# Ordering of the landmark, Toeplitz and pseudo-inverse work on the tensor engine, and the schedule of the value-output matmuls

A Trainium2 kernel in raw Bass, reviewed for correctness before it was run.

## The reference

~~~python
import numpy as np
import jax
import jax.numpy as jnp
def _softmax(x, axis=-1):
    return jax.nn.softmax(x, axis=axis)
def _gelu(x):
    return jax.nn.gelu(x, approximate=True)
def _silu(x):
    return jax.nn.silu(x)
def _sigmoid(x):
    return jax.nn.sigmoid(x)
def _layernorm(x, axis=-1, eps=1e-05):
    m = jnp.mean(x, axis=axis, keepdims=True)
    v = jnp.var(x, axis=axis, keepdims=True)
    return (x - m) / jnp.sqrt(v + eps)
def _scatter_add(tgt, idx, src, axis=0):
    return tgt.at[idx].add(src)
def _segment_sum(src, seg, n):
    return jax.ops.segment_sum(src, seg, n)
kernel_name = 'mk_sandwich_d1_jaxref_r8_96b4a2'
def setup_inputs(seed: int=0):
    np.random.seed(seed)
    _w = jnp.asarray
    def _L0_attn_setup():
        import jax, jax.numpy as jnp
        import numpy as np
        HEADS, DIM_HEAD, LANDMARKS, PINV_ITERS = (8, 64, 32, 6)
        WQK_DIM = 32
        CONV_K = 33
        def moore_penrose_pinv(x, iters):
            I = jnp.eye(x.shape[-1], dtype=x.dtype)
            abs_x = jnp.abs(x)
            scale = jnp.max(abs_x.sum(-1)) * jnp.max(abs_x.sum(-2))
            z = jnp.swapaxes(x, -1, -2) / scale
            for _ in range(iters):
                xz = x @ z
                z = 0.25 * z @ (13 * I - xz @ (15 * I - xz @ (7 * I - xz)))
            return z
        def nystrom_attention(x, qkv_w, out_w, out_b, conv_w):
            b, n, d = x.shape
            h, dh, m = (HEADS, DIM_HEAD, LANDMARKS)
            scale = dh ** (-0.5)
            qkv = x @ qkv_w
            q, k, v = jnp.split(qkv, 3, axis=-1)
            split = lambda t: t.reshape(b, n, h, dh).transpose(0, 2, 1, 3)
            q, k, v = (split(q) * scale, split(k), split(v))
            l = n // m
            q_l = q.reshape(b, h, m, l, dh).mean(axis=3)
            k_l = k.reshape(b, h, m, l, dh).mean(axis=3)
            attn1 = jax.nn.softmax(jnp.einsum('bhid,bhjd->bhij', q, k_l), axis=-1)
            attn2 = jax.nn.softmax(jnp.einsum('bhid,bhjd->bhij', q_l, k_l), axis=-1)
            attn3 = jax.nn.softmax(jnp.einsum('bhid,bhjd->bhij', q_l, k), axis=-1)
            attn2_inv = moore_penrose_pinv(attn2, PINV_ITERS)
            out = attn1 @ (attn2_inv @ (attn3 @ v))
            pad = CONV_K // 2
            res = jax.lax.conv_general_dilated(v, conv_w, window_strides=(1, 1), padding=((pad, pad), (0, 0)), dimension_numbers=('NCHW', 'OIHW', 'NCHW'), feature_group_count=h)
            out = out + res
            out = out.transpose(0, 2, 1, 3).reshape(b, n, h * dh)
            return out @ out_w + out_b
        def _reference_tuple_inner(dense, adj_rows, adj_cols, adj_vals, wq, wk, wv_w, wv_b, qkv_w, out_w, out_b, conv_w):
            b, n, d = dense.shape
            xg = nystrom_attention(dense, qkv_w, out_w, out_b, conv_w)
            enc = xg[0] + dense
            q = enc @ wq
            k = enc @ wk
            scores = jnp.einsum('bid,bjd->bij', q, k) / jnp.sqrt(jnp.float32(WQK_DIM))
            data = scores[0]
            contrib = adj_vals * data[adj_rows, adj_cols]
            A_raw = jax.ops.segment_sum(contrib, adj_rows, num_segments=n)
            alpha = jax.nn.softmax(A_raw)
            value = dense @ wv_w + wv_b
            xl = alpha[:, None] * value
            wei = jax.nn.sigmoid(-xl)
            sw = wei * wei
            xo = xl * 2 * sw + 2 * enc * (1 - sw)
            return (xo, A_raw)
        key = jax.random.key(seed)
        ks = jax.random.split(key, 12)
        n, d, E = (1024, 128, 16384)
        inner = HEADS * DIM_HEAD
        s = lambda fan: (1.0 / np.sqrt(fan)).astype(np.float32) if isinstance(fan, np.ndarray) else np.float32(1.0 / np.sqrt(fan))
        return {'dense': jax.random.normal(ks[0], (1, n, d), jnp.float32), 'adj_rows': jax.random.randint(ks[1], (E,), 0, n), 'adj_cols': jax.random.randint(ks[2], (E,), 0, n), 'adj_vals': jax.random.uniform(ks[3], (E,), jnp.float32), 'wq': jax.random.normal(ks[4], (d, WQK_DIM), jnp.float32) * s(d), 'wk': jax.random.normal(ks[5], (d, WQK_DIM), jnp.float32) * s(d), 'wv_w': jax.random.normal(ks[6], (d, d), jnp.float32) * s(d), 'wv_b': jnp.zeros((d,), jnp.float32), 'qkv_w': jax.random.normal(ks[7], (d, 3 * inner), jnp.float32) * s(d), 'out_w': jax.random.normal(ks[8], (inner, d), jnp.float32) * s(inner), 'out_b': jnp.zeros((d,), jnp.float32), 'conv_w': jax.random.normal(ks[9], (HEADS, 1, CONV_K, 1), jnp.float32) * s(CONV_K)}
    _L0_attn_in = _L0_attn_setup()
    def _L0_ffn_setup():
        import jax, jax.numpy as jnp
        import numpy as np
        TOP_K = 2
        key = jax.random.key(seed)
        ks = jax.random.split(key, 6)
        B, S, H, F, E = (4, 256, 128, 512, 8)
        x = jax.random.normal(ks[0], (B, S, H), dtype=jnp.float32)
        gate_w = jax.random.normal(ks[1], (E, H), dtype=jnp.float32) * 0.02
        W1 = jax.random.normal(ks[2], (E, H, F), dtype=jnp.float32) * (1.0 / np.sqrt(H))
        b1 = jnp.zeros((E, F), dtype=jnp.float32)
        W2 = jax.random.normal(ks[3], (E, F, H), dtype=jnp.float32) * (1.0 / np.sqrt(F))
        b2 = jnp.zeros((E, H), dtype=jnp.float32)
        sW1 = jax.random.normal(ks[4], (H, F), dtype=jnp.float32) * (1.0 / np.sqrt(H))
        sb1 = jnp.zeros((F,), dtype=jnp.float32)
        sW2 = jax.random.normal(ks[5], (F, H), dtype=jnp.float32) * (1.0 / np.sqrt(F))
        sb2 = jnp.zeros((H,), dtype=jnp.float32)
        return {'x': x, 'gate_w': gate_w, 'W1': W1, 'b1': b1, 'W2': W2, 'b2': b2, 'sW1': sW1, 'sb1': sb1, 'sW2': sW2, 'sb2': sb2}
    _L0_ffn_in = _L0_ffn_setup()
    _d = {'L0_attn_dense': _L0_attn_in['dense'], 'L0_attn_adj_rows': _L0_attn_in['adj_rows'], 'L0_attn_adj_cols': _L0_attn_in['adj_cols'], 'L0_attn_adj_vals': _L0_attn_in['adj_vals'], 'L0_attn_wq': _L0_attn_in['wq'], 'L0_attn_wk': _L0_attn_in['wk'], 'L0_attn_wv_w': _L0_attn_in['wv_w'], 'L0_attn_wv_b': _L0_attn_in['wv_b'], 'L0_attn_qkv_w': _L0_attn_in['qkv_w'], 'L0_attn_out_w': _L0_attn_in['out_w'], 'L0_attn_out_b': _L0_attn_in['out_b'], 'L0_attn_conv_w': _L0_attn_in['conv_w'], 'L0_ffn_gate_w': _L0_ffn_in['gate_w'], 'L0_ffn_W1': _L0_ffn_in['W1'], 'L0_ffn_b1': _L0_ffn_in['b1'], 'L0_ffn_W2': _L0_ffn_in['W2'], 'L0_ffn_b2': _L0_ffn_in['b2'], 'L0_ffn_sW1': _L0_ffn_in['sW1'], 'L0_ffn_sb1': _L0_ffn_in['sb1'], 'L0_ffn_sW2': _L0_ffn_in['sW2'], 'L0_ffn_sb2': _L0_ffn_in['sb2']}
    _x0 = _d['L0_attn_dense']
    _d['L0_attn_dense'] = jax.random.normal(jax.random.fold_in(jax.random.key(seed), 1), (4, 1024, 128), dtype=_x0.dtype)
    del _x0
    return _d
def reference(L0_attn_dense, L0_attn_adj_rows, L0_attn_adj_cols, L0_attn_adj_vals, L0_attn_wq, L0_attn_wk, L0_attn_wv_w, L0_attn_wv_b, L0_attn_qkv_w, L0_attn_out_w, L0_attn_out_b, L0_attn_conv_w, L0_ffn_gate_w, L0_ffn_W1, L0_ffn_b1, L0_ffn_W2, L0_ffn_b2, L0_ffn_sW1, L0_ffn_sb1, L0_ffn_sW2, L0_ffn_sb2):
    def _L0_attn_ref(dense, adj_rows, adj_cols, adj_vals, wq, wk, wv_w, wv_b, qkv_w, out_w, out_b, conv_w):
        import jax, jax.numpy as jnp
        import numpy as np
        HEADS, DIM_HEAD, LANDMARKS, PINV_ITERS = (8, 64, 32, 6)
        WQK_DIM = 32
        CONV_K = 33
        def moore_penrose_pinv(x, iters):
            I = jnp.eye(x.shape[-1], dtype=x.dtype)
            abs_x = jnp.abs(x)
            scale = jnp.max(abs_x.sum(-1)) * jnp.max(abs_x.sum(-2))
            z = jnp.swapaxes(x, -1, -2) / scale
            for _ in range(iters):
                xz = x @ z
                z = 0.25 * z @ (13 * I - xz @ (15 * I - xz @ (7 * I - xz)))
            return z
        def nystrom_attention(x, qkv_w, out_w, out_b, conv_w):
            b, n, d = x.shape
            h, dh, m = (HEADS, DIM_HEAD, LANDMARKS)
            scale = dh ** (-0.5)
            qkv = x @ qkv_w
            q, k, v = jnp.split(qkv, 3, axis=-1)
            split = lambda t: t.reshape(b, n, h, dh).transpose(0, 2, 1, 3)
            q, k, v = (split(q) * scale, split(k), split(v))
            l = n // m
            q_l = q.reshape(b, h, m, l, dh).mean(axis=3)
            k_l = k.reshape(b, h, m, l, dh).mean(axis=3)
            attn1 = jax.nn.softmax(jnp.einsum('bhid,bhjd->bhij', q, k_l), axis=-1)
            attn2 = jax.nn.softmax(jnp.einsum('bhid,bhjd->bhij', q_l, k_l), axis=-1)
            attn3 = jax.nn.softmax(jnp.einsum('bhid,bhjd->bhij', q_l, k), axis=-1)
            attn2_inv = moore_penrose_pinv(attn2, PINV_ITERS)
            out = attn1 @ (attn2_inv @ (attn3 @ v))
            pad = CONV_K // 2
            res = jax.lax.conv_general_dilated(v, conv_w, window_strides=(1, 1), padding=((pad, pad), (0, 0)), dimension_numbers=('NCHW', 'OIHW', 'NCHW'), feature_group_count=h)
            out = out + res
            out = out.transpose(0, 2, 1, 3).reshape(b, n, h * dh)
            return out @ out_w + out_b
        def _reference_tuple_inner(dense, adj_rows, adj_cols, adj_vals, wq, wk, wv_w, wv_b, qkv_w, out_w, out_b, conv_w):
            b, n, d = dense.shape
            xg = nystrom_attention(dense, qkv_w, out_w, out_b, conv_w)
            enc = xg[0] + dense
            q = enc @ wq
            k = enc @ wk
            scores = jnp.einsum('bid,bjd->bij', q, k) / jnp.sqrt(jnp.float32(WQK_DIM))
            data = scores[0]
            contrib = adj_vals * data[adj_rows, adj_cols]
            A_raw = jax.ops.segment_sum(contrib, adj_rows, num_segments=n)
            alpha = jax.nn.softmax(A_raw)
            value = dense @ wv_w + wv_b
            xl = alpha[:, None] * value
            wei = jax.nn.sigmoid(-xl)
            sw = wei * wei
            xo = xl * 2 * sw + 2 * enc * (1 - sw)
            return (xo, A_raw)
        return _reference_tuple_inner(dense, adj_rows, adj_cols, adj_vals, wq, wk, wv_w, wv_b, qkv_w, out_w, out_b, conv_w)[0]
    def _L0_ffn_ref(x, gate_w, W1, b1, W2, b2, sW1, sb1, sW2, sb2):
        import jax, jax.numpy as jnp
        import numpy as np
        TOP_K = 2
        B, S, H = x.shape
        E = gate_w.shape[0]
        x_flat = x.reshape(-1, H)
        logits = x_flat @ gate_w.T
        probs = jax.nn.softmax(logits.astype(jnp.float32), axis=-1)
        top_w, sel = jax.lax.top_k(probs, TOP_K)
        top_w = top_w / jnp.sum(top_w, axis=-1, keepdims=True)
        combine = jnp.sum(jax.nn.one_hot(sel, E, dtype=top_w.dtype) * top_w[..., None], axis=1)
        combine = combine.astype(x.dtype)
        h = jax.nn.gelu(jnp.einsum('th,ehf->tef', x_flat, W1) + b1[None], approximate=False)
        y = jnp.einsum('tef,efh->teh', h, W2) + b2[None]
        out = jnp.einsum('teh,te->th', y, combine)
        sh = jax.nn.gelu(x_flat @ sW1 + sb1, approximate=False)
        out = out + sh @ sW2 + sb2
        return out.reshape(B, S, H)
    x = L0_attn_dense
    x = x + _layernorm(_L0_attn_ref(_layernorm(x, axis=-1), L0_attn_adj_rows, L0_attn_adj_cols, L0_attn_adj_vals, L0_attn_wq, L0_attn_wk, L0_attn_wv_w, L0_attn_wv_b, L0_attn_qkv_w, L0_attn_out_w, L0_attn_out_b, L0_attn_conv_w), axis=-1)
    x = x + _layernorm(_L0_ffn_ref(_layernorm(x, axis=-1), L0_ffn_gate_w, L0_ffn_W1, L0_ffn_b1, L0_ffn_W2, L0_ffn_b2, L0_ffn_sW1, L0_ffn_sb1, L0_ffn_sW2, L0_ffn_sb2), axis=-1)
    return x
_drawn_inputs = setup_inputs
def setup_inputs(seed=0):
    import zlib
    import numpy as np
    out = dict(_drawn_inputs(seed))
    spreads = {'L0_attn_wv_b': (0.0, 0.8),
     'L0_attn_out_b': (0.0, 0.1),
     'L0_ffn_b1': (0.0, 0.291),
     'L0_ffn_b2': (0.0, 0.1),
     'L0_ffn_sb1': (0.0, 0.1),
     'L0_ffn_sb2': (0.0, 0.1)}
    factors = {'L0_attn_adj_vals': 8.0, 'L0_attn_wq': 7.019, 'L0_attn_wk': 5.353, 'L0_attn_wv_w': 7.263}
    for name, (base, spread) in spreads.items():
        noise = np.random.default_rng([zlib.crc32(name.encode()), seed]).standard_normal(out[name].shape)
        drawn = base * np.exp(spread * noise) if base else spread * noise
        out[name] = jnp.asarray(drawn.astype(out[name].dtype))
    for name, factor in factors.items():
        out[name] = (out[name] * factor).astype(out[name].dtype)
    return out
~~~

## The kernel before

This version failed with a data race:

~~~text
PsumBankConflict: PSUM bank conflict (core 0): PE WRITE(PS) and the earlier Activation READ(PS) both use PSUM bank 1, partitions 0-31, and nothing orders them: the earlier instruction is Activation instruction #24 and engine PE is only synchronized with Activation instructions through #22. Two engines may not access one 2048-byte PSUM bank within the same 32-partition quadrant at the same time, reads included and whether or not their bytes overlap (here partitions 0-127 on Activation and 0-127 on PE): the bank is one single-ported RAM per partition and the hardware does not arbitrate. On trn2 the NEFF runs to completion and NRT reports TRAINIUM_NC_ERROR_TYPE_PSUM_COLLISION (NRT_EXEC_COMPLETED_WITH_ERR, code 1004), a colliding read can return corrupted data and a colliding Activation or DVE write is mostly dropped; measured for every pairing of a PE write, an Activation read or write and a DVE read or write in one block, clean across quadrants and across banks. Order the two with a semaphore wait, or put them on different banks. (neuron-cc's scheduler fences such pairs, in a pass concourse does not run; Tile serializes the accesses to each PSUM bank.)
Prior Instruction I-1148 : ACT TensorCopy out=[dt.float32@Gq_90_set+256:[[512, 128], [1, 256]]] in=[dt.float32@PS_set+768:[[4096, 128], [1, 256]]]  update:S[g_copied]++1
[cut]
~~~

Parts that the change does not touch are left out, as marked.

~~~python
from contextlib import ExitStack
import concourse.bass as bass
from concourse import mybir
ALU = mybir.AluOpType
ACT = mybir.ActivationFunctionType
AX = mybir.AxisListType.X
RED = bass.bass_isa.ReduceOp
F32, F32R, BF16 = mybir.dt.float32, mybir.dt.float32r, mybir.dt.bfloat16
I32, U32 = mybir.dt.int32, mybir.dt.uint32
P = 128
EPS = 1e-5
LANDMARKS, PINV_ITERS, HEADS = 32, 6, 8
def spread(ap, axis, n):
    shape = list(ap.shape)
    shape[axis] = n
    return ap.broadcast_to(shape)
class Chain:
    def __init__(self, eng, sem, base=0):
        self.eng, self.sem, self.base, self.n = eng, sem, base, 0
    def mark(self, ins):
        self.n += 1
        return ins.then_inc(self.sem, 1)
# ... lines 23 to 36 left out
def after(eng, sem, value):
    if not isinstance(value, int) or value > 0:
        eng.wait_ge(sem, value)
def over_chunks(eng, chunks, body):
    body(0, 0, True, False)
    with eng.Fori(0, (chunks - 2) // 2) as i:
        body(i * 2 + 1, 1, False, False)
        body(i * 2 + 2, 0, False, False)
    body(chunks - 1, 1, False, True)
def sandwich_kernel(nc, dense, rows, cols, vals, wq, wk, wv_w, wv_b, qkv_w, out_w, out_b, conv_w,
                    gate_w, W1, b1, W2, b2, sW1, sb1, sW2, sb2, out):
    B, N, D = dense.shape
    QK = wq.shape[1]
    E, _, F = W1.shape
    H, TAPS = HEADS, conv_w.shape[2]
    DH = qkv_w.shape[1] // 3 // H
    LM = LANDMARKS
    TB = N // P
    NT = B * TB
    FC = F // P
    K9 = E + 1
    CH = 4
    CW = CH * P
    WIN = P - (TAPS - 1)
    NWIN = -(-N // WIN)
    PAD = (TAPS - 1) // 2
    EC = rows.shape[0] // P
    G = H * LM // P
    assert D == P and DH == 64 and LM == 32 and G == 2 and F == CW and B * LM == P and H == 8
    LOG_N = N.bit_length() - 1
    assert N == 1 << LOG_N
    scores_dram = nc.dram_tensor("scores", (N * N, 1), F32)
    taps_dram = nc.dram_tensor("taps", (H, WIN + P - 1), F32)
    NTAP = WIN + P - 1
    with ExitStack() as ctx:
# ... lines 72 to 85 left out
        X = own("X", [P, NT, P], F32)
# ... lines 87 to 102 left out
        NCOL = B2 + E
# ... lines 104 to 106 left out
        o = base1
        YT, o = at("YT", [P, H, NWIN * WIN], F32, o)
        A1, o = at("A1", [P, TB, H * LM], F32, o)
        A1T, o = at("A1T", [P, G, N], F32, o)
# ... lines 111 to 118 left out
        VO, o = at("VO", [P, H, P], F32, o)
        toep, o = at("toep", [P, H, WIN], F32, o)
        band, _ = at("band", [P, H, WIN], F32, base1)
        flip, _ = at("flip", [P, P], F32, base1 + 4 * H * WIN)
        xw, o = at("xw", [P, NWIN, P], F32, o)
        qkT, o = at("qkT", [P, 2, N], F32, o)
# ... lines 125 to 170 left out
        ghl, o = at("ghl", [P, 2, FC, 2, CW], F32R, o)
        x2hl, o = at("x2hl", [P, 2, 2, CW], F32R, o)
        x2T, o = at("x2T", [P, CW], F32, o)
        cb, o = at("cb", [P, 2, CW], F32, o)
        acc, o = at("acc", [P, 2, CW], F32, o)
        prod, _ = at("prod", [P, 2, CW], F32, xg_at)
        x1, o = at("x1", [P, 2, CH, P], F32, o)
        xl, o = at("xl", [P, CH, P], F32, o)
        sw, o = at("sw", [P, CH, P], F32, o)
        yy, o = at("yy", [P, CH, P], F32, o)
        fin, o = at("fin", [P, CH, P], F32, o)
        st6, o = at("st6", [P, CH, 6], F32, o)
        mv4, o = at("mv4", [P, 2 * CH, 2], F32, o)
        newton, o = at("newton", [P, 4, 2 * CH], F32, o)
        guess, o = at("guess", [P, 2 * CH], I32, o)
        logit, o = at("logit", [P, CH, E], F32, o)
        top, o = at("top", [P, CH, 8], F32, o)
        topi, o = at("topi", [P, CH, 8], U32, o)
        topf, o = at("topf", [P, CH, 8], F32, o)
        gap, o = at("gap", [P, CH], F32, o)
        share, o = at("share", [P, 3, CH], F32, o)
        hot, o = at("hot", [P, 2, CH, E], F32, o)
        comb, o = at("comb", [P, CH, E], F32, o)
        c16, o = at("c16", [P, CH, 2 * E], F32R, o)
        cT_r, o = at("cT_r", [2 * E, 2, CW], F32R, o)
        assert o <= 229344, o
        PS = ctx.enter_context(nc.psum_tensor("PS", [P, 8, 512], F32))
        names = """x_loaded0 x_loaded1 x_loaded2 x_loaded3 win_zeroed win_loaded qkvw_loaded wo_loaded taps_loaded rows_in_loaded edges_loaded
            small_loaded taps_padded taps_stored band_loaded toep_in_psum toep_copied ident_made pool_step dve_step act_step
            cI_made Xn_ready win_ready xT_in_psum xT_copied cols_in_psum cols_copied wT_in_psum wT_copied
            vo_in_psum vo_copied lm_summed ql_in_psum ql_copied lscores_in_psum lscores_read A2_exped A2_ready
            xbd_ready xbdT_in_psum colsum_in_psum landstats_ready landstats_max z_ready g_in_psum g_copied
            l3_in_psum l3_max l3_exped l1_in_psum l1_shifted l1_exped l1_ready conv_in_psum conv_copied
            e3T_in_psum e3T_copied a1T_in_psum a1T_copied tT_in_psum tT_copied u_in_psum u_copied
            pinv_p_in_psum pT_copied pinv_t_ready pinv_t2_in_psum pinv_z_in_psum pinv_z_ready zT_copied
            n_in_psum n_copied xg_in_psum xgT_ready encT_ready qk_in_psum qk_copied scores_in_psum
            scores_copied scores_stored0 scores_stored1 xgtok_in_psum xgtok_copied idx_ready gathered_all onehot_ready
            rhs3_ready araw_in_psum araw_max araw_maxed alpha_neg alpha_exped alpha_summed alpha_ready wqk_padded
            value_in_psum value_ready enc_ready wstage_loaded0 wstage_loaded1 w_high w_low
            xl_ready th_done sw_ready mixed mix_normed x1_ready fin_normed x2_ready x2T_in_psum x2T_copied x2_split logits_in_psum gap_ready share_ready
            c16_ready cT_in_psum cT_copied h_in_psum gelu_done0 gelu_done1 gelu_done2 gelu_done3
            high_done0 high_done1 high_done2 high_done3 low_done0 low_done1 low_done2 low_done3 cb_in_psum cb_copied
            y_in_psum y_used prod_added acc_ready accT_in_psum fin_ready out_stored var_ready std_ready eps_made""".split()
        s = {n: ctx.enter_context(nc.semaphore(n)) for n in names}
        half_sb = eps_sb[:, 1:2]
        def step(T, k):
            return T * K9 + k
        HIGH_BY_ACT = 2
        LOW_BY_POOL = 2
        mx3, neg3, sum3, rec3 = small[:, 0:2], small[:, 2:4], small[:, 4:6], small[:, 6:8]
        mx10, sum10 = small[:, 8:18], small[:, 18:28]
        lstat, lmax, inv_s, sprod = small[:, 28:30], small[:, 30:32], small[:, 32:33], small[:, 33:34]
        araw, amx, amx_all, aneg, aexp = (small[:, 34:42], small[:, 42:43], small[:, 43:44], small[:, 44:45],
                                          small[:, 45:53])
        asum, asum_all, arec, rsum8 = small[:, 53:54], small[:, 54:55], small[:, 55:56], small[:, 56:64]
        NPIECE = 2 * TB
        block = ctx.enter_context(nc.Block())
        CONV = 2 * NWIN
        STAGES = 4 * PINV_ITERS
        beside = {name: [range(0)] * STAGES for name in ("l3", "l1", "conv", "e3T", "a1T", "tT", "vo")}
        for g in range(G):
            beside["l3"][g] = range(g, g + 1)
        for n in range(4):
            beside["l1"][4 + n] = range(n, n + 1)
        for stage in range(1, STAGES):
            a = 2 * stage - 2 if stage < 4 else stage + 2 if stage < 8 else 2 * stage - 6
            b_ = a + (1 if 4 <= stage < 8 else 2)
            beside["conv"][stage] = range(min(a, CONV), min(b_, CONV))
        for k in range(2):
            beside["e3T"][14 + k] = beside["a1T"][16 + k] = range(2 * k, 2 * k + 2)
        for k in range(4):
            beside["tT"][17 + k] = range(2 * k, 2 * k + 2)
        for k in range(2 * H):
            stage = 10 + k * 14 // (2 * H)
            beside["vo"][stage] = range(beside["vo"][stage].start or k, k + 1)
        def tiles_of(b):
            return slice(b * TB, (b + 1) * TB)
        @block.sync
        def _(sp):
            sp.dma_start(x[:, tiles_of(0), :], dense[0].rearrange("(t p) d -> p t d", p=P)).then_inc(s["x_loaded0"], 16)
            sp.dma_start(x[:, tiles_of(1), :], dense[1].rearrange("(t p) d -> p t d", p=P)).then_inc(s["x_loaded1"], 16)
            sp.dma_start(qkvw[:], qkv_w).then_inc(s["qkvw_loaded"], 16)
            for b in range(2, B):
                sp.dma_start(x[:, tiles_of(b), :], dense[b].rearrange("(t p) d -> p t d", p=P))\
                    .then_inc(s[f"x_loaded{b}"], 16)
            sp.dma_start(wo_sb[:], out_w.rearrange("(c p) n -> p c n", p=P)).then_inc(s["wo_loaded"], 16)
            sp.dma_start(taps_sb[:], conv_w[:, 0, :, 0]).then_inc(s["taps_loaded"], 16)
            sp.dma_start(rows_in[0:E * FC, :], b1.rearrange("e (c p) -> (e c) p", p=P)).then_inc(s["rows_in_loaded"], 16)
            sp.dma_start(rows_in[E * FC:K9 * FC, :], sb1.rearrange("(c p) -> c p", p=P)).then_inc(s["rows_in_loaded"], 16)
            sp.dma_start(rows_in[OUTB:OUTB + 1, :], out_b.rearrange("(a p) -> a p", a=1)).then_inc(s["rows_in_loaded"], 16)
            sp.dma_start(rows_in[SB2:SB2 + 1, :], sb2.rearrange("(a p) -> a p", a=1)).then_inc(s["rows_in_loaded"], 16)
            sp.dma_start(rows_in[GATE:GATE + E, :], gate_w).then_inc(s["rows_in_loaded"], 16)
            sp.dma_start(rows_in[B2:B2 + E, :], b2).then_inc(s["rows_in_loaded"], 16)
            sp.wait_ge(s["win_zeroed"], 2)
            sp.dma_start(xw[PAD:P, 0, :], dense[0, 0:P - PAD, :]).then_inc(s["win_loaded"], 16)
            inner = bass.AP(dense.tensor, dense.offset + (WIN - PAD) * D, [[D, P], [WIN * D, NWIN - 2], [1, D]])
            sp.dma_start(xw[:, 1:NWIN - 1, :], inner).then_inc(s["win_loaded"], 16)
            last = N - ((NWIN - 1) * WIN - PAD)
            sp.dma_start(xw[0:last, NWIN - 1, :], dense[0, N - last:N, :]).then_inc(s["win_loaded"], 16)
            sp.wait_ge(s["taps_padded"], 1)
            sp.dma_start(taps_dram[:, :], taps_pad[:]).then_inc(s["taps_stored"], 16)
            sp.wait_ge(s["taps_stored"], 16)
            sp.dma_start(band[:], bass.AP(taps_dram, 0, [[1, P], [NTAP, H], [1, WIN]]))\
                .then_inc(s["band_loaded"], 16)
            sp.dma_start(wqk_sb[:, 0, 0:QK], wq).then_inc(s["small_loaded"], 16)
            sp.dma_start(wqk_sb[:, 1, 0:QK], wk).then_inc(s["small_loaded"], 16)
            sp.dma_start(wv_sb[:], wv_w).then_inc(s["small_loaded"], 16)
            sp.dma_start(wvb_sb[:], wv_b.partition_broadcast(P)).then_inc(s["small_loaded"], 16)
            for dst, src in ((rows_i, rows), (cols_i, cols), (vals_sb, vals)):
                sp.dma_start(dst[:], src.rearrange("(p j) -> p j", p=P)).then_inc(s["edges_loaded"], 16)
            for r in range(TB):
                sp.wait_ge(s["scores_copied"], 2 * r + 2)
                sp.dma_start(bass.AP(scores_dram, r * P * N, [[N, P], [1, N]]), dstage[:, r % 2, :])\
                    .then_inc(s[f"scores_stored{r % 2}"], 16)
            for e in range(K9):
                w1 = W1[e] if e < E else sW1
                w2 = W2[e] if e < E else sW2
                if e >= 2:
                    sp.wait_ge(s["w_low"], 2 * (e - 1))
                else:
                    sp.wait_ge(s["xgtok_copied"], 2)
                    sp.wait_ge(s["scores_copied"], NPIECE)
                sp.dma_start(wstage[:, e % 2, 0, :], w1).then_inc(s[f"wstage_loaded{e % 2}"], 16)
                sp.dma_start(wstage[:, e % 2, 1, :].rearrange("p (c h) -> p c h", c=FC),
                             w2.rearrange("(c p) h -> p c h", p=P)).then_inc(s[f"wstage_loaded{e % 2}"], 16)
            with sp.Fori(0, B) as b:
                for half in range(2):
                    T = b * 2 + half
                    sp.wait_ge(s["fin_ready"], T + 1)
                    sp.dma_start(out[bass.ds(b, 1), half * CW:(half + 1) * CW, :].rearrange("b (t p) d -> p (b t) d", p=P),
                                 fin[:]).then_inc(s["out_stored"], 16)
            sp.wait_ge(s["out_stored"], 16 * NT // CH)
        @block.gpsimd
        def _(pool):
            ps = Chain(pool, s["pool_step"])
            ps.mark(pool.memset(ident[:], 0.0))
            ps.mark(pool.memset(blockones[:], 0.0))
            pool.memset(xw[:, 0, :], 0.0).then_inc(s["win_zeroed"], 1)
            pool.memset(xw[:, NWIN - 1, :], 0.0).then_inc(s["win_zeroed"], 1)
            ps.wait()
            pool.affine_select(out=ident[:], in_=ident[:], compare_op=ALU.not_equal, fill=1.0, base=0,
                               pattern=[[-1, P]], channel_multiplier=1).then_inc(s["ident_made"], 1)
            pool.wait_ge(s["win_zeroed"], 2)
            pool.wait_ge(s["ident_made"], 1)
            for q in range(P // LM):
                ps.done(pool.memset(blockones[q * LM:(q + 1) * LM, q * LM:(q + 1) * LM], 1.0))
            pool.drain().then_inc(s["ident_made"], 1)
            pool.iota(iota_row[:], pattern=[[1, P]], base=0, channel_multiplier=0,
                      allow_small_or_imprecise_dtypes=True).then_inc(s["ident_made"], 1)
            pool.wait_ge(s["ident_made"], 3)
            selw = E3[0:2 * E, 0, :].rearrange("k (e p) -> k e p", e=E)
            ps.done(pool.memset(selw, 0.0))
            for base in (0, -E):
                ps.done(pool.affine_select(out=selw, in_=selw, compare_op=ALU.not_equal, fill=1.0, base=base,
                                           pattern=[[-1, E], [0, P]], channel_multiplier=1))
            pool.tensor_copy(sel_r[:], selw).then_inc(s["ident_made"], 1)
            ps.done(pool.memset(flip[:], 0.0))
            pool.affine_select(out=flip[:], in_=flip[:], compare_op=ALU.not_equal, fill=1.0, base=1 - P,
                               pattern=[[1, P]], channel_multiplier=1).then_inc(s["ident_made"], 1)
            pool.wait_ge(s["landstats_ready"], 1)
            pool.partition_all_reduce(lmax, lstat, P, RED.max).then_inc(s["landstats_max"], 1)
# ... lines 332 to 400 left out
        def _(act):
# ... lines 402 to 419 left out
            for g in range(2, NT // CH):
                xT_copy(g)
                if g == 3 or g == 5:
                    std((g + 1) // 2, TB)
            act.wait_ge(s["cols_in_psum"], 1)
# ... lines 425 to 435 left out
            act.activation(Gq[:, 0, :], PS[:, 1, 0:H * LM], ACT.Copy, scale=float(DH) ** -0.5)
            act.copy(Gq[:, 1, :], PS[:, 1, H * LM:2 * H * LM]).then_inc(s["g_copied"], 1)
            for k in range(2):
                act.wait_ge(s["toep_in_psum"], k + 1)
                act.copy(toep[:, 4 * k:4 * k + 4, :], PS[:, (2, 7)[k], 0:4 * WIN].rearrange("p (h m) -> p h m", h=4))\
                    .then_inc(s["toep_copied"], 1)
            def l3_exp(g):
# ... lines 443 to 445 left out
            def conv_copy(n):
                act.wait_ge(s["conv_in_psum"], n + 1)
                w, hh = n // 2, n % 2
                act.copy(YT[:, 4 * hh:4 * hh + 4, w * WIN:(w + 1) * WIN],
                         PS[:, (2, 7)[n % 2], 0:4 * WIN].rearrange("p (h m) -> p h m", h=4))\
                    .then_inc(s["conv_copied"], 1)
            def l1_exp(n):
# ... lines 453 to 459 left out
            def a1T_copy(n):
                act.wait_ge(s["a1T_in_psum"], n + 1)
                g, q = n // 2, n % 2
                act.copy(A1T[:, g, q * 512:(q + 1) * 512], PS[:, (2, 7)[n % 2], :]).then_inc(s["a1T_copied"], 1)
            for stage in range(STAGES):
                it, st = divmod(stage, 4)
                if st == 0:
# ... lines 467 to 472 left out
                if stage:
                    for n in beside["l3"][stage - 1]:
                        l3_exp(n)
                    for n in beside["l1"][stage - 1]:
                        l1_exp(n)
                for n in beside["conv"][stage]:
                    conv_copy(n)
                for n in beside["e3T"][stage]:
                    e3T_copy(n)
                for n in beside["a1T"][stage]:
                    a1T_copy(n)
            act.wait_ge(s["tT_in_psum"], 1)
# ... lines 485 to 557 left out
        def _(dve):
# ... lines 559 to 563 left out
            def pad_taps():
                dve.wait_ge(s["taps_loaded"], 16)
                dve.tensor_copy(taps_pad[:, WIN - 1:WIN - 1 + TAPS], taps_sb[:, ::-1]).then_inc(s["taps_padded"], 1)
            norms = [0]
            def layernorm(src, dst, n, ready):
# ... lines 569 to 596 left out
            layernorm(lambda t: xw[:, t, :], lambda t: xw[:, t, :], NWIN, s["win_ready"])
            dve.wait_ge(s["ident_made"], 4)
            for k, c in enumerate((7.0, 15.0, 13.0)):
                ds.mark(dve.tensor_scalar(cI[:, k, :], ident[:], c, None, ALU.mult))
# ... lines 601 to 639 left out
            def l1_norm(n):
# ... lines 641 to 646 left out
                dve.wait_ge(s["l1_ready"], n + 1)
            for stage in range(STAGES):
                it, st = divmod(stage, 4)
                if st < 3:
# ... lines 651 to 659 left out
                else:
                    dve.wait_ge(s["pinv_z_in_psum"], it + 1)
                    dve.tensor_scalar(z[:], PS[:, 0, 256:512].rearrange("p (g n) -> p g n", g=G), 0.25, None, ALU.mult)\
                        .then_inc(s["pinv_z_ready"], 1)
                for n in beside["l3"][stage]:
                    l3_maximum(n)
                for n in beside["l1"][stage]:
                    l1_shift(n)
                if stage >= 2:
                    for n in beside["l1"][stage - 2]:
                        l1_norm(n)
                if stage == 4:
# ... lines 672 to 754 left out
            OTHER = slice(CH, 2 * CH)
# ... lines 756 to 869 left out
            newton_steps(OTHER, 3)
            mix_normed()
            x1_moments(0, 0)
            x1_normed(0)
            x2_split(0, 0)
            route(0)
            over_chunks(dve, NT // CH, expert_steps)
            reduce_expert(NT // CH - 1, 1, K9 - 1)
            result_moments(NT // CH - 1)
            rsqrt(EPS)
            newton_steps(slice(0, CH), 3)
            result_normed(NT // CH - 1)
        @block.tensor
        def _(pe):
            pe.wait_ge(s["ident_made"], 1)
            def xT_group(g):
                pe.wait_ge(s["Xn_ready"], CH * (g + 1))
                if g >= 4:
                    pe.wait_ge(s["xT_copied"], g - 3)
                for t in range(CH):
                    m = pe.transpose(PS[:, 3 + g % 4, t * P:(t + 1) * P], X[:, g * CH + t, :], ident[:])
                m.then_inc(s["xT_in_psum"], 1)
            xT_group(0)
            xT_group(1)
            pe.wait_ge(s["qkvw_loaded"], 16)
            for k in range(3):
                for c in range(4):
                    m = pe.transpose(PS[:, k, c * P:(c + 1) * P], qkvw[:, (4 * k + c) * P:(4 * k + c + 1) * P], ident[:])
                m.then_inc(s["wT_in_psum"], 1)
            pe.wait_ge(s["wo_loaded"], 16)
            pe.wait_ge(s["wT_copied"], 3)
            for h in range(H):
                r = slice(DH * (h % 2), DH * (h % 2) + DH)
                m = pe.matmul(PS[:, h % 2, (h // 2) * P:(h // 2 + 1) * P], wT[r, 2, h // 2, :], wo_sb[r, h // 2, :],
                              start=True, stop=True)
                if h >= H - 2:
                    m.then_inc(s["vo_in_psum"], 1)
            for g in range(2, NT // CH):
                xT_group(g)
            pe.wait_ge(s["rows_in_loaded"], 96)
            pe.transpose(PS[:, 7, 0:NCOL], rows_in[:], ident[0:NCOL, 0:NCOL]).then_inc(s["cols_in_psum"], 1)
            pe.wait_ge(s["lm_summed"], B)
            pe.wait_ge(s["cols_copied"], 1)
            for k in range(2):
                for c in range(4):
                    m = pe.matmul(PS[:, (2, 7)[k], c * P:(c + 1) * P], qkvw[:, (4 * k + c) * P:(4 * k + c + 1) * P],
                                  lmT[:], start=True, stop=True)
                m.then_inc(s["ql_in_psum"], 1)
            pe.wait_ge(s["ql_copied"], 2)
            pe.wait_ge(s["vo_copied"], 2)
            for odd in range(2):
                r = slice(DH * odd, DH * odd + DH)
                for h in range(odd, H, 2):
                    q, c = h % 4, h // 2
                    pe.matmul(PS[q * LM:(q + 1) * LM, 0, (h // 4) * LM:(h // 4 + 1) * LM], qlT[r, c, 0:LM],
                              klT[r, c, 0:LM], start=True, stop=True)
                    for b in range(B):
                        m = pe.matmul(PS[b * LM:(b + 1) * LM, 0, (G + h) * LM:(G + h + 1) * LM],
                                      qlT[r, c, b * LM:(b + 1) * LM], klT[r, c, b * LM:(b + 1) * LM],
                                      start=True, stop=True)
                m.then_inc(s["lscores_in_psum"], 1)
                if not odd:
                    pe.wait_ge(s["lscores_in_psum"], 1)
            for odd in range(2):
                r = slice(DH * odd, DH * odd + DH)
                for k, l in enumerate((klT, qlT)):
                    for h in range(odd, H, 2):
                        m = pe.matmul(PS[:, 1, (k * H + h) * LM:(k * H + h + 1) * LM], wT[r, k, h // 2, :],
                                      l[r, h // 2, 0:LM], start=True, stop=True)
                m.then_inc(s["g_in_psum"], 1)
                if not odd:
                    pe.wait_ge(s["g_in_psum"], 1)
            pe.wait_ge(s["band_loaded"], 16)
            pe.wait_ge(s["ident_made"], 5)
            for k in range(2):
                pe.matmul(PS[:, (2, 7)[k], 0:4 * WIN], flip[:], band[:, 4 * k:4 * k + 4, :], start=True, stop=True)\
                    .then_inc(s["toep_in_psum"], 1)
            pe.wait_ge(s["xbd_ready"], G)
            for g in range(G):
                m = pe.transpose(PS[:, 0, g * P:(g + 1) * P], x_bd[:, g, :], ident[:])
            m.then_inc(s["xbdT_in_psum"], 1)
            pe.wait_ge(s["ident_made"], 2)
            pe.wait_ge(s["A2_ready"], 1)
            pe.matmul(PS[:, 0, 256:512], blockones[:], A2[:, G:G + H, :].rearrange("p h j -> p (h j)"),
                      start=True, stop=True).then_inc(s["colsum_in_psum"], 1)
            def l3_step(g):
                if g == 0:
                    pe.wait_ge(s["g_copied"], 1)
                for c in range(2):
                    pe.matmul(PS[:, 3 + 2 * g + c, :], Gq[:, 1, g * P:(g + 1) * P], xT[:, c * 512:(c + 1) * 512],
                              start=True, stop=True).then_inc(s["l3_in_psum"], 1)
            def conv_step(n):
                w, hh = n // 2, n % 2
                if n == 0:
                    pe.wait_ge(s["win_ready"], NWIN)
                    pe.wait_ge(s["toep_copied"], 2)
                if n >= 2:
                    pe.wait_ge(s["conv_copied"], n - 1)
                pe.matmul(PS[:, (2, 7)[n % 2], 0:4 * WIN], xw[:, w, :], toep[:, 4 * hh:4 * hh + 4, :],
                          start=True, stop=True).then_inc(s["conv_in_psum"], 1)
            def l1_step(n):
                pe.wait_ge(s["l3_exped"], n // 2 + 1)
                for t in range(2):
                    tile = 2 * n + t
                    m = pe.matmul(PS[:, 3 + n, t * 256:(t + 1) * 256], xT[:, tile * P:(tile + 1) * P], Gq[:, 0, :],
                                  start=True, stop=True)
                m.then_inc(s["l1_in_psum"], 1)
            def e3T_step(n):
                pe.wait_ge(s["conv_copied"], CONV - 1 + n if n < 2 else CONV)
                if n >= 2:
                    pe.wait_ge(s["e3T_copied"], n - 1)
                for t in range(2):
                    for g in range(G):
                        tile = 2 * n + t
                        m = pe.transpose(PS[:, (2, 7)[n % 2], (2 * t + g) * P:(2 * t + g + 1) * P],
                                         E3[:, g, tile * P:(tile + 1) * P], ident[:])
                m.then_inc(s["e3T_in_psum"], 1)
            def a1T_step(n):
                pe.wait_ge(s["e3T_copied"], min(n + 3, 4))
                if n >= 2:
                    pe.wait_ge(s["a1T_copied"], n - 1)
                pe.wait_ge(s["l1_ready"], 4)
                g, q = n // 2, n % 2
                for t in range(4):
                    m = pe.transpose(PS[:, (2, 7)[n % 2], t * P:(t + 1) * P], A1[:, 4 * q + t, g * P:(g + 1) * P], ident[:])
                m.then_inc(s["a1T_in_psum"], 1)
            def tT_step(n):
                if n == 0:
                    pe.wait_ge(s["e3T_copied"], 4)
                m = pe.matmul(PS[:, 3, 0:G * P], X[:, n, :], E3T[:, n, :], start=(n == 0), stop=(n == TB - 1))
                if n == TB - 1:
                    m.then_inc(s["tT_in_psum"], 1)
            def vo_step(n):
                c, h = divmod(n, H)
                if h == 0:
                    pe.wait_ge(s["l1_shifted"], 3 + c)
                    pe.wait_ge(s["conv_copied"], CONV if c else 2 * -(-512 // WIN))
                pe.matmul(PS[:, 5 + c, :], VO[:, h, :], YT[:, h, c * 512:(c + 1) * 512], start=(h == 0), stop=False)
            pe.wait_ge(s["z_ready"], 3)
            for stage in range(STAGES):
                it, st = divmod(stage, 4)
                if st == 0:
                    if it:
                        pe.wait_ge(s["pinv_z_ready"], it)
                        pe.wait_ge(s["zT_copied"], it)
                    for g in range(G):
                        pe.matmul(PS[:, 0, g * P:(g + 1) * P], xT_bd[:, g, :], z[:, g, :], start=True, stop=True)
                    for g in range(G):
                        m = pe.matmul(PS[:, 1, g * P:(g + 1) * P], z[:, g, :], xT_bd[:, g, :],
                                      start=True, stop=True)
                    m.then_inc(s["pinv_p_in_psum"], 1)
                elif st < 3:
                    pe.wait_ge(s["pT_copied"], it + 1)
                    pe.wait_ge(s["pinv_t_ready"], 3 * it + st)
                    for g in range(G):
                        m = pe.matmul(PS[:, 0, (st % 2) * 256 + g * P:(st % 2) * 256 + (g + 1) * P], pT[:, g, :],
                                      tt[:, st - 1, g, :], start=True, stop=True)
                    m.then_inc(s["pinv_t2_in_psum"], 1)
                else:
                    pe.wait_ge(s["pinv_t_ready"], 3 * it + 3)
                    for g in range(G):
                        pe.matmul(PS[:, 0, 256 + g * P:256 + (g + 1) * P], zT[:, g, :], tt[:, 2, g, :], start=True, stop=True)
                    for g in range(G):
                        m = pe.matmul(PS[:, 1, 256 + g * P:256 + (g + 1) * P], tt[:, 2, g, :], zT[:, g, :],
                                      start=True, stop=True)
                    m.then_inc(s["pinv_z_in_psum"], 1)
                for n in beside["l3"][stage]:
                    l3_step(n)
                for n in beside["l1"][stage]:
                    l1_step(n)
                for n in beside["conv"][stage]:
                    conv_step(n)
                for n in beside["e3T"][stage]:
                    e3T_step(n)
                for n in beside["a1T"][stage]:
                    a1T_step(n)
                for n in beside["tT"][stage]:
                    tT_step(n)
                for n in beside["vo"][stage]:
                    vo_step(n)
            pe.wait_ge(s["tT_copied"], 1)
            for h in range(H):
                q = h % 4
                m = pe.matmul(PS[q * LM:(q + 1) * LM, 4, (h // 4) * P:(h // 4 + 1) * P], TT_sb[:, h * LM:(h + 1) * LM],
                              VO[:, h, :], start=True, stop=True)
            m.then_inc(s["u_in_psum"], 1)
            pe.wait_ge(s["u_copied"], G)
            pe.wait_ge(s["zT_copied"], PINV_ITERS)
            for g in range(G):
                m = pe.matmul(PS[:, 3, g * P:(g + 1) * P], zT[:, g, :], U_sb[:, g, :], start=True, stop=True)
            m.then_inc(s["n_in_psum"], 1)
            pe.wait_ge(s["n_copied"], 1)
            pe.wait_ge(s["a1T_copied"], 4)
            for c in range(2):
                for g in range(G):
                    m = pe.matmul(PS[:, 5 + c, :], N_sb[:, g, :], A1T[:, g, c * 512:(c + 1) * 512], start=False,
                                  stop=(g == G - 1))
                m.then_inc(s["xg_in_psum"], 1)
            pe.wait_ge(s["small_loaded"], 64)
            pe.wait_ge(s["wqk_padded"], 1)
            for k in range(2):
                for c in range(2):
                    pe.wait_ge(s["encT_ready"], c + 1)
                    pe.matmul(PS[:, 2 * k + c, :], wqk_sb[:, k, :], encT[:, c * 512:(c + 1) * 512],
                              start=True, stop=True).then_inc(s["qk_in_psum"], 1)
            pe.wait_ge(s["qk_copied"], 4)
            for n in range(NPIECE):
                r, c = n // 2, n % 2
                if n >= 4:
                    pe.wait_ge(s["scores_copied"], n - 3)
                pe.matmul(PS[:, 4 + n % 4, :], qkT[:, 0, r * P:(r + 1) * P], qkT[:, 1, c * 512:(c + 1) * 512],
                          start=True, stop=True).then_inc(s["scores_in_psum"], 1)
            for n in range(2):
                for t in range(4):
                    m = pe.transpose(PS[:, n, t * P:(t + 1) * P], xgT[:, (4 * n + t) * P:(4 * n + t + 1) * P], ident[:])
                m.then_inc(s["xgtok_in_psum"], 1)
            for c in range(NT // CH):
# ... lines 1087 to 1089 left out
                for t in range(CH):
                    tile = c * CH + t
                    m = pe.matmul(PS[:, 4 + c % 4, t * P:(t + 1) * P], xT[:, tile * P:(tile + 1) * P], wv_sb[:],
                                  start=True, stop=True)
                m.then_inc(s["value_in_psum"], 1)
            pe.wait_ge(s["onehot_ready"], 4)
# ... lines 1096 to 1100 left out
            m.then_inc(s["araw_in_psum"], 1)
            pe.wait_ge(s["ident_made"], 4)
            def x2_transposes(T):
                pe.wait_ge(s["x2_ready"], T + 1)
# ... lines 1105 to 1108 left out
            def logits(T):
                pe.wait_ge(s["x2T_copied"], T + 1)
                for t in range(CH):
                    m = pe.matmul(PS[:, 7, t * E:(t + 1) * E], x2T[:, t * P:(t + 1) * P], colsT[:, GATE:GATE + E],
                                  start=True, stop=True)
                m.then_inc(s["logits_in_psum"], 1)
            def c_transposes(T):
# ... lines 1116 to 1119 left out
            def up(T, slot, k):
                w = k - 1 if k else E
                m = step(T, k)
                for f in range(FC):
                    after(pe, s[f"high_done{f}" if f < HIGH_BY_ACT else f"gelu_done{f}"], m)
                    cols_ = slice(f * P, (f + 1) * P)
                    pe.matmul(PS[:, f, :], wsp[:, w, 0, cols_], x2hl[:, slot, 0, :], start=True, stop=False)
                    pe.matmul(PS[:, f, :], wsp[:, w, 0, cols_], x2hl[:, slot, 1, :], start=False, stop=False)
                    pe.matmul(PS[:, f, :], wsp[:, w, 1, cols_], x2hl[:, slot, 0, :], start=False, stop=True)\
                        .then_inc(s["h_in_psum"], 1)
            def down(T, slot, k):
# ... lines 1131 to 1168 left out
            def spread_weights(T, slot, k):
                pe.wait_ge(s["cT_copied"], T + 1)
                after(pe, s["cb_copied"], T * E + k - 1)
                pe.matmul(PS[:, 6, :], sel_r[:, k - 1, :], cT_r[:, slot, :], start=True, stop=True)\
                    .then_inc(s["cb_in_psum"], 1)
            x2_transposes(0)
# ... lines 1175 to 1178 left out
_INS = ['L0_attn_dense', 'L0_attn_adj_rows', 'L0_attn_adj_cols', 'L0_attn_adj_vals', 'L0_attn_wq', 'L0_attn_wk',
# ... lines 1180 to 1182 left out
def kernel(**inputs):
# ... lines 1184 to 1189 left out
    for name in _INS:
        a = _np.ascontiguousarray(inputs[name])
        arrays[f"in_{name}_dram"] = a
        args.append(nc.dram_tensor(f"in_{name}_dram", a.shape, _mybir.dt.from_np(a.dtype), kind="ExternalInput").ap())
    shape = inputs['L0_attn_dense'].shape
    args.append(nc.dram_tensor("out_0_dram", shape, _mybir.dt.float32, kind="ExternalOutput").ap())
# ... lines 1196 to 1199 left out
~~~

## The change

The Newton–Schulz pseudo-inverse runs in 24 stages on PSUM banks 0 and 1. Softmax scores, convolution, transposes and value-output products are threaded beside it on the other banks. The change makes the tensor engine wait for the copy of the folded landmark weights `Gq` before the first stage reuses bank 1. It issues the Toeplitz matmuls after the column-sum matmul, so the xbd transposes and the column sum do not wait for the band load. The sixteen value-output steps are now listed by stage with a comprehension.

~~~diff
--- before.py
+++ after.py
@@ -239,11 +239,10 @@
         for k in range(2):
             beside["e3T"][14 + k] = beside["a1T"][16 + k] = range(2 * k, 2 * k + 2)
         for k in range(4):
             beside["tT"][17 + k] = range(2 * k, 2 * k + 2)
-        for k in range(2 * H):
-            stage = 10 + k * 14 // (2 * H)
-            beside["vo"][stage] = range(beside["vo"][stage].start or k, k + 1)
+        for stage in range(10, STAGES):
+            beside["vo"][stage] = [k for k in range(2 * H) if 10 + k * (STAGES - 10) // (2 * H) == stage]
         def tiles_of(b):
             return slice(b * TB, (b + 1) * TB)
         @block.sync
         def _(sp):
@@ -938,24 +937,22 @@
                                       l[r, h // 2, 0:LM], start=True, stop=True)
                 m.then_inc(s["g_in_psum"], 1)
                 if not odd:
                     pe.wait_ge(s["g_in_psum"], 1)
-            pe.wait_ge(s["band_loaded"], 16)
-            pe.wait_ge(s["ident_made"], 5)
-            for k in range(2):
-                pe.matmul(PS[:, (2, 7)[k], 0:4 * WIN], flip[:], band[:, 4 * k:4 * k + 4, :], start=True, stop=True)\
-                    .then_inc(s["toep_in_psum"], 1)
             pe.wait_ge(s["xbd_ready"], G)
             for g in range(G):
                 m = pe.transpose(PS[:, 0, g * P:(g + 1) * P], x_bd[:, g, :], ident[:])
             m.then_inc(s["xbdT_in_psum"], 1)
             pe.wait_ge(s["ident_made"], 2)
             pe.wait_ge(s["A2_ready"], 1)
             pe.matmul(PS[:, 0, 256:512], blockones[:], A2[:, G:G + H, :].rearrange("p h j -> p (h j)"),
                       start=True, stop=True).then_inc(s["colsum_in_psum"], 1)
+            pe.wait_ge(s["band_loaded"], 16)
+            pe.wait_ge(s["ident_made"], 5)
+            for k in range(2):
+                pe.matmul(PS[:, (2, 7)[k], 0:4 * WIN], flip[:], band[:, 4 * k:4 * k + 4, :], start=True, stop=True)\
+                    .then_inc(s["toep_in_psum"], 1)
             def l3_step(g):
-                if g == 0:
-                    pe.wait_ge(s["g_copied"], 1)
                 for c in range(2):
                     pe.matmul(PS[:, 3 + 2 * g + c, :], Gq[:, 1, g * P:(g + 1) * P], xT[:, c * 512:(c + 1) * 512],
                               start=True, stop=True).then_inc(s["l3_in_psum"], 1)
             def conv_step(n):
@@ -1004,8 +1001,9 @@
                 if h == 0:
                     pe.wait_ge(s["l1_shifted"], 3 + c)
                     pe.wait_ge(s["conv_copied"], CONV if c else 2 * -(-512 // WIN))
                 pe.matmul(PS[:, 5 + c, :], VO[:, h, :], YT[:, h, c * 512:(c + 1) * 512], start=(h == 0), stop=False)
+            pe.wait_ge(s["g_copied"], 1)
             pe.wait_ge(s["z_ready"], 3)
             for stage in range(STAGES):
                 it, st = divmod(stage, 4)
                 if st == 0:
~~~

## The check

The check is the build for the chip, then a run in the instruction-level simulator with its race detector on. The run must end, and the outputs must be finite and agree with the reference within bounds. The ways it can end:

A. it passes
B. a data race: two accesses to the same memory (SBUF, PSUM or DRAM) that nothing orders, a PSUM bank conflict among them
C. a semaphore race: a wait that different increments can meet, or an increment or clear that is not ordered with a wait and can change what the wait sees
D. deadlock or hang: instructions wait on each other for ever, whether the build finds the cycle, the simulator stops, or the run times out
E. NaN or inf turns up in an output or on the way
F. wrong values: finite, but they differ from the reference by more than the check allows
G. a read of memory that was never written or still holds another tile's data, or an access out of bounds
H. the build refuses the kernel: no space, an operand or instruction that the hardware rules do not allow, or a check of the builder such as low-precision accumulation
I. the chip stops the program with an error

## The review, before the run

**The reported conflict, bank 1.** The `g` matmuls write `PS[:, 1, 0:512]`, and ACT reads both halves, with `g_copied` on the second copy. Stage 0 then writes `PS[:, 1, 0:256]`. `pe.wait_ge(s["g_copied"], 1)` now precedes the stage loop, so PE is ordered after ACT #24 and hence #23. The same wait covers `l3_step` and `l1_step`, which read `Gq`, so dropping it from `l3_step` loses nothing.

**Deadlock from the move.** PE now runs xbd transposes, column sum, Toeplitz, `g_copied`, `z_ready`. ACT runs the two `Gq` copies, the two `toep` copies, then the stages.
- The old report shows PE synchronised with ACT through #22 at the conflict, after `xbd_ready`, `A2_ready` and `z_ready`. Those waits therefore need nothing from ACT after #22, and ACT parked on `toep_in_psum` cannot block them.
- `band_loaded` comes from `taps_padded` and SP. It was already reached before xbd in the old order.
- `g_copied` needs only `g_in_psum` at 2, which precedes it on PE.

**Moved reads.** `blockones` is guarded by `ident_made >= 2`, the increment on the drain after its memsets. Pool's increments come in program order. `band` and `flip` lie inside `YT` (3584 of 33792 bytes). `conv_copy` overwrites them only after `toep_copied` and a later matmul. Banks 2 and 7 are free after `ql_copied >= 2`. ACT still learns of Pool's `sel_r` copy through `toep_in_psum` before it writes `E3`.

**Value-output schedule.** The old expression lost k=0: at stage 10, `start or k` turned 0 into 1. The new list gives 10:{0,1}, 11–16:{2..7}, 17:{8,9}, 18–23:{10..15}, sixteen steps each once. Step 0 brings back `start=True` on bank 5 and the c=0 waits.
- `l1_shifted >= 3` frees bank 5, used by l1 n=2 at stage 6.
- `conv_copied >= 12` covers windows 0–5, columns 0–575, so 0:512 is complete. Fourteen conv copies are due by stage 9, so it cannot hang.
- k=8 waits for 22 copies and `l1_shifted >= 4`, due long before stage 17.
- No other matmul starts a group in bank 5 or 6 before the `start=False` `N_sb` matmuls, so the written bits survive.

**Pseudo-inverse banks.**
- Bank 0: the first write follows `z_ready` 3, each later one `pinv_t_ready` 3it+1, 3it+2, 3it+3 or `pinv_z_ready`.
- Bank 1: stage 3 follows `pT_copied`, and the next stage 0 follows `zT_copied`.

**Other banks.**
- conv: 22 steps over stages 1–13; step n waits for copy n-2 through `conv_copied >= n-1`.
- e3T: waits for 21 and 22 conv copies on banks 2 and 7.
- a1T: waits for 3 and then 4 e3T copies.
- tT: bank 3, after `l1_ready >= 4`, with one start.
- u: bank 4, after `tT_copied`; n returns to bank 3 after `u_copied`.

**ACT and DVE progress.** `l1_exp(n)` runs at ACT stage 5+n and `l1_norm(n)` at DVE stage 6+n. No cycle appears.

**Algebra.** `matmul(xT_bd, z)` gives xz and the swapped call its transpose. The flipped band gives tap[p-m]. Padding rows normalise to zero.

**Least trust.** Everything after stage 0 has not been shown to run in this arrangement, and much of it is cut. One example is bank 0 at `qk`. The last DVE read of z (`pinv_z_ready` 6) has no explicit PE wait, so the order rests on `encT_ready` or an earlier copy coming from DVE after it. A hidden race there, or a value error, is the main residue.

Chances: A 0.65, B 0.13, C 0.02, D 0.05, E 0.02, F 0.09, G 0.02, H 0.01, I 0.01.

Forecast: A

## The result

The version passed the check.

## Why

**Bank 1 between the `g` matmuls and stage 0.** The failed run decides the cause. It names Activation instruction #24, reading `PS_set+768` for 256 elements, that is columns 256 to 511 of bank 1, with `update:S[g_copied]++1`. That is `act.copy(Gq[:, 1, :], PS[:, 1, H * LM:2 * H * LM])`. PE was synchronised only through #22, so the first `Gq` copy was not covered either.

In the earlier code `g_copied` was waited for only inside `l3_step`. That function runs in stage 0 after the stage's own matmuls, and those already write `PS[:, 1, g * P:(g + 1) * P]`. The PE instruction itself is cut from the report. By code order, this is the first bank 1 write after the `g` matmuls.

Now `pe.wait_ge(s["g_copied"], 1)` stands before the stage loop. The increment is on the second copy, and ACT issues the first copy before it. `l3_step` and `l1_step` read `Gq` later, so they are covered too. Moving this line below the loop's first bank 1 write would bring the reported conflict back.

**The moved Toeplitz matmuls.** On ACT the code order is `Gq` copies, `toep` copies, stage loop. On PE it is `xbd_ready`, `A2_ready`, column sum, Toeplitz, `g_copied`, `z_ready`. ACT stands at `toep_in_psum` while PE works towards it.

The failed run had passed PE's waits up to stage 0 with nothing of ACT needed beyond #22. So those waits do not depend on the `toep` copies. Had the matmuls gone below the stage loop, PE would have stuck at the latest in `conv_step(0)` of stage 1. It waits there for `toep_copied` 2, while ACT waits for `toep_in_psum` (not run).

**The value-output table.** In the old loop `range(beside["vo"][stage].start or k, k + 1)` gives `range(0, 1)` for k = 0. For k = 1, also stage 10, the start 0 counts as false and the result is `range(1, 2)`. Step 0 was lost. The new list gives stage 10 steps 0 and 1, stages 11 to 16 steps 2 to 7, stage 17 steps 8 and 9, and stages 18 to 23 steps 10 to 15.

Step 0 carries `start=(h == 0)` for bank 5. `l1_step(2)` had used that bank with two starts, one per half. The Trainium skill's page "PSUM — Partial Sum Buffer" says that such a start clears the written bits of the whole bank in the quadrants it writes, here all four. Columns 256 to 511 therefore keep their bits set and columns 0 to 255 do not.

Without step 0, step 1 would have added to the old data in the upper half and overwritten the lower half. Head 0's convolution term would also be missing for the first 512 rows. On a chip that would be finite wrong values. The earlier run stopped before this could show (not run).

The lost waits would not have made a race by themselves. In stage 10, `conv_step(15)` already waits for `conv_copied` 14, more than the 12 that step 0 asks for. In place of `l1_shifted` 3, PE's stage 8 already waits for `pinv_z_ready` 2, which DVE raises in its stage 7, after the `l1_shift(2)` of its stage 6.

**The sum kept open in banks 5 and 6.** The `N_sb` matmuls use `start=False`. In between, tT and n use bank 3, u uses bank 4, and the convolution and transposes use banks 2 and 7. Nothing clears the bits.

**What is not settled.** No run separates the three edits. Whether the Toeplitz move was needed for correctness is not shown. Bank 0 at the `qk` matmuls has no explicit wait for the last `pinv_z_ready`. The pass shows that the detector found it ordered, but the lines that do so are left out.

## On a chip

No run on a chip is shown. By the skill's page on PSUM, a collision there raises status 1004 and can corrupt reads, so the pass rests on the detector's view of the semaphores being complete. Agreement of the ScalarE functions and of the split-precision matmuls with the reference on silicon is also open, since nothing shown measures it.

## The review in hindsight

The review forecast A and was right. Three steps decided it. It placed the new `g_copied` wait before the stage loop and noted that it covers both `Gq` copies and all later readers. It used the number #22 from the failed run to show that PE's earlier waits need nothing from ACT's `toep` copies, which closes the deadlock question without the cut lines. It also expanded the value-output table by hand and found that the old expression dropped k = 0.

One thing was left short: it said that step 0 "brings back `start=True` on bank 5" without saying what its absence did. Working out the written bits after the two starts of `l1_step(2)` would have shown that this was a second fault behind the reported race.

Its doubt about bank 0 at `qk` was reasonable from the lines shown, and the run raised nothing there.

## What to carry to other kernels

When a PSUM bank passes from one phase to the next, put the wait for the last reader on each other engine before the first write of the new phase, not only at the first use of the data that the reader produced. When matmuls are moved on one engine, list the waits that now stand before them and check that none depends on work that another engine does only after it has waited for those matmuls. A race report may show one fault of several: expand schedule tables by hand, and beware of `or` on a value that can be 0. A step lost at the head of an accumulation loses its start flag as well as its term.
